# Re-timing of the chunk pipeline: per-step slots on all engines, PSUM user order, and row statistics moved one chunk further ahead

A Trainium2 kernel in raw Bass, reviewed for correctness before it was run.

## The reference

~~~python
import numpy as np
import jax
import jax.numpy as jnp
def _softmax(x, axis=-1):
    return jax.nn.softmax(x, axis=axis)
def _gelu(x):
    return jax.nn.gelu(x, approximate=True)
def _silu(x):
    return jax.nn.silu(x)
def _sigmoid(x):
    return jax.nn.sigmoid(x)
def _layernorm(x, axis=-1, eps=1e-05):
    m = jnp.mean(x, axis=axis, keepdims=True)
    v = jnp.var(x, axis=axis, keepdims=True)
    return (x - m) / jnp.sqrt(v + eps)
def _scatter_add(tgt, idx, src, axis=0):
    return tgt.at[idx].add(src)
def _segment_sum(src, seg, n):
    return jax.ops.segment_sum(src, seg, n)
kernel_name = 'mk_recurrent_d1_jaxref_r2_cd6356'
def setup_inputs(seed: int=0):
    np.random.seed(seed)
    _w = jnp.asarray
    def _L0_attn_setup():
        import jax, jax.numpy as jnp
        import numpy as np
        from jax.scipy.linalg import expm
        EPS = 1e-05
        def _layernorm(x, g, b):
            m = x.mean(-1, keepdims=True)
            v = ((x - m) ** 2).mean(-1, keepdims=True)
            return (x - m) / jnp.sqrt(v + EPS) * g + b
        H, S, K = (512, 64, 3)
        B, T = (4, 2048)
        key = jax.random.key(seed)
        ks = jax.random.split(key, 12)
        sc = 0.02
        inp = {'x': jax.random.normal(ks[0], (B, T, H), jnp.float32), 'A': -jnp.abs(jax.random.normal(ks[1], (S, S), jnp.float32) * sc), 'dt_A': jnp.asarray(0.1, jnp.float32), 'B_w': jax.random.normal(ks[2], (S, H), jnp.float32) * sc, 'B_b': jnp.zeros((S,), jnp.float32), 'C_w': jax.random.normal(ks[3], (S, H), jnp.float32) * sc, 'C_b': jnp.zeros((S,), jnp.float32), 'D_w': jax.random.normal(ks[4], (H, S), jnp.float32) * sc, 'D_b': jnp.zeros((H,), jnp.float32), 'conv_w': jax.random.normal(ks[5], (H, 1, K), jnp.float32) * sc, 'conv_b': jnp.zeros((H,), jnp.float32), 'gate_w': jax.random.normal(ks[6], (2 * H, H), jnp.float32) * sc, 'gate_b': jnp.zeros((2 * H,), jnp.float32), 'ln_in_g': jnp.ones((H,), jnp.float32), 'ln_in_b': jnp.zeros((H,), jnp.float32), 'ln_st_g': jnp.ones((S,), jnp.float32), 'ln_st_b': jnp.zeros((S,), jnp.float32)}
        return inp
    _L0_attn_in = _L0_attn_setup()
    def _L0_ffn_setup():
        import jax, jax.numpy as jnp
        import numpy as np
        key = jax.random.key(seed)
        k1, k2, k3, k4, k5 = jax.random.split(key, 5)
        d_in, d_out, r = (512, 512, 32)
        x = jax.random.normal(k1, (8, 4096, d_in), dtype=jnp.float32)
        W = jax.random.normal(k2, (d_out, d_in), dtype=jnp.float32) * (1.0 / np.sqrt(d_in))
        b = jax.random.normal(k3, (d_out,), dtype=jnp.float32) * 0.01
        V_r = jax.random.normal(k4, (d_in, r), dtype=jnp.float32) * (1.0 / np.sqrt(d_in))
        C = jax.random.normal(k5, (d_out, r), dtype=jnp.float32) * (1.0 / np.sqrt(r))
        return {'x': x, 'W': W, 'b': b, 'V_r': V_r, 'C': C}
    _L0_ffn_in = _L0_ffn_setup()
    _d = {'L0_attn_x': _L0_attn_in['x'], 'L0_attn_A': _L0_attn_in['A'], 'L0_attn_dt_A': _L0_attn_in['dt_A'], 'L0_attn_B_w': _L0_attn_in['B_w'], 'L0_attn_B_b': _L0_attn_in['B_b'], 'L0_attn_C_w': _L0_attn_in['C_w'], 'L0_attn_C_b': _L0_attn_in['C_b'], 'L0_attn_D_w': _L0_attn_in['D_w'], 'L0_attn_D_b': _L0_attn_in['D_b'], 'L0_attn_conv_w': _L0_attn_in['conv_w'], 'L0_attn_conv_b': _L0_attn_in['conv_b'], 'L0_attn_gate_w': _L0_attn_in['gate_w'], 'L0_attn_gate_b': _L0_attn_in['gate_b'], 'L0_attn_ln_in_g': _L0_attn_in['ln_in_g'], 'L0_attn_ln_in_b': _L0_attn_in['ln_in_b'], 'L0_attn_ln_st_g': _L0_attn_in['ln_st_g'], 'L0_attn_ln_st_b': _L0_attn_in['ln_st_b'], 'L0_ffn_W': _L0_ffn_in['W'], 'L0_ffn_b': _L0_ffn_in['b'], 'L0_ffn_V_r': _L0_ffn_in['V_r'], 'L0_ffn_C': _L0_ffn_in['C']}
    _x0 = _d['L0_attn_x']
    _d['L0_attn_x'] = jax.random.normal(jax.random.fold_in(jax.random.key(seed), 1), (8, 2048, 512), dtype=_x0.dtype)
    del _x0
    return _d
def reference(L0_attn_x, L0_attn_A, L0_attn_dt_A, L0_attn_B_w, L0_attn_B_b, L0_attn_C_w, L0_attn_C_b, L0_attn_D_w, L0_attn_D_b, L0_attn_conv_w, L0_attn_conv_b, L0_attn_gate_w, L0_attn_gate_b, L0_attn_ln_in_g, L0_attn_ln_in_b, L0_attn_ln_st_g, L0_attn_ln_st_b, L0_ffn_W, L0_ffn_b, L0_ffn_V_r, L0_ffn_C):
    def _L0_attn_ref(x, A, dt_A, B_w, B_b, C_w, C_b, D_w, D_b, conv_w, conv_b, gate_w, gate_b, ln_in_g, ln_in_b, ln_st_g, ln_st_b):
        import jax, jax.numpy as jnp
        import numpy as np
        from jax.scipy.linalg import expm
        EPS = 1e-05
        def _layernorm(x, g, b):
            m = x.mean(-1, keepdims=True)
            v = ((x - m) ** 2).mean(-1, keepdims=True)
            return (x - m) / jnp.sqrt(v + EPS) * g + b
        Bt, T, H = x.shape
        K = conv_w.shape[-1]
        pad = K // 2
        x_norm = _layernorm(x, ln_in_g, ln_in_b)
        xc = jnp.transpose(x_norm, (0, 2, 1))
        xc = jax.lax.conv_general_dilated(xc, conv_w, window_strides=(1,), padding=[(pad, pad)], dimension_numbers=('NCH', 'OIH', 'NCH'), feature_group_count=H)
        xc = xc + conv_b[None, :, None]
        x_norm = x_norm + jnp.transpose(xc, (0, 2, 1))
        gate_all = x_norm @ gate_w.T + gate_b
        gate, input_gate = (gate_all[..., :H], gate_all[..., H:])
        gate = jax.nn.sigmoid(gate)
        Bm = x_norm * jax.nn.sigmoid(input_gate) @ B_w.T + B_b
        Cm = x_norm @ C_w.T + C_b
        A_bar = expm(dt_A * A)
        def step(state, bc):
            b_t, c_t = bc
            s = state @ A_bar + b_t
            s = _layernorm(s, ln_st_g, ln_st_b)
            return (s, c_t * s)
        state0 = jnp.zeros((Bt, A.shape[0]), x.dtype)
        _, ys = jax.lax.scan(step, state0, (jnp.transpose(Bm, (1, 0, 2)), jnp.transpose(Cm, (1, 0, 2))))
        ssm = jnp.transpose(ys, (1, 0, 2))
        ssm = ssm @ D_w.T + D_b
        return ssm * gate
    def _L0_ffn_ref(x, W, b, V_r, C):
        import jax, jax.numpy as jnp
        import numpy as np
        base = jnp.einsum('bsd,od->bso', x, W) + b
        correction = jnp.einsum('bsr,or->bso', jnp.einsum('bsd,dr->bsr', x, V_r), C)
        return base + correction
    x = L0_attn_x
    xn = _layernorm(x, axis=-1)
    s = _L0_attn_ref(xn, L0_attn_A, L0_attn_dt_A, L0_attn_B_w, L0_attn_B_b, L0_attn_C_w, L0_attn_C_b, L0_attn_D_w, L0_attn_D_b, L0_attn_conv_w, L0_attn_conv_b, L0_attn_gate_w, L0_attn_gate_b, L0_attn_ln_in_g, L0_attn_ln_in_b, L0_attn_ln_st_g, L0_attn_ln_st_b)
    g = _silu(_L0_ffn_ref(xn, L0_ffn_W, L0_ffn_b, L0_ffn_V_r, L0_ffn_C))
    x = x + s * g
    return x
_drawn_inputs = setup_inputs
def setup_inputs(seed=0):
    import zlib
    import numpy as np
    out = dict(_drawn_inputs(seed))
    spreads = {'L0_attn_B_b': (0.0, 1.356),
     'L0_attn_C_b': (0.0, 0.482),
     'L0_attn_D_b': (0.0, 0.1),
     'L0_attn_conv_b': (0.0, 0.8),
     'L0_attn_gate_b': (0.0, 2.0),
     'L0_attn_ln_in_g': (1.0, 0.6),
     'L0_attn_ln_in_b': (0.0, 0.8),
     'L0_attn_ln_st_g': (1.0, 0.586),
     'L0_attn_ln_st_b': (0.0, 0.556)}
    factors = {'L0_attn_A': 64.0,
     'L0_attn_B_w': 3.975,
     'L0_attn_conv_w': 8.0,
     'L0_attn_gate_w': 3.423,
     'L0_ffn_b': 64.0}
    for name, (base, spread) in spreads.items():
        noise = np.random.default_rng([zlib.crc32(name.encode()), seed]).standard_normal(out[name].shape)
        drawn = base * np.exp(spread * noise) if base else spread * noise
        out[name] = jnp.asarray(drawn.astype(out[name].dtype))
    for name, factor in factors.items():
        out[name] = (out[name] * factor).astype(out[name].dtype)
    return out
~~~

## The kernel before

This version passed the check below.

Parts that the change does not touch are left out, as marked.

~~~python
from contextlib import ExitStack
import numpy as np
import concourse.bass as bass
from concourse import mybir
ALU = mybir.AluOpType
ACT = mybir.ActivationFunctionType
F32 = mybir.dt.float32
I32 = mybir.dt.int32
AX_X = mybir.AxisListType.X
P = 128
B = 8
T = 2048
H = 512
S = 64
R = 32
KH = H // P
CT = 64
NC = T // CT
TOK = B * CT
NJ = TOK // P
BJ = B // NJ
EPS = 1e-5
SQUARINGS = 20
TERMS = 12
OUT = ["out_even", "out_odd"]
VEC = ["ln_g", "ln_b", "conv_w0", "conv_w1", "conv_w2", "conv_b", "gate_b", "in_gate_b", "ffn_b", "D_b"]
SMALL = {"A": (0, S), "AT": (S, S), "st_g": (2 * S, 1), "st_b": (2 * S + 1, 1), "C_b": (2 * S + 2, 1),
         "dt": (2 * S + 3, 1), "pow": (2 * S + 4, SQUARINGS), "inv": (2 * S + 4 + SQUARINGS, SQUARINGS)}
SMALL_W = 2 * S + 4 + 2 * SQUARINGS
T_USERS = [("wr", 0, "C")] + [("z", k, "A") for k in range(KH)] + [("x", k, "A") for k in range(KH)] \
    + [("o", j, "C") for j in range(NJ)] + [("d", 0, "A")]
M_USERS = [("ffn", m, "F") for m in range(KH)] + [("ssm", m, "C") for m in range(KH)] \
    + [("gate", m, "F") for m in range(3)] + [("ig", m, "A") for m in range(KH)] \
    + [("b", 0, "A"), ("gate", 3, "F"), ("c", 0, "A")]
PE_FFN = range(0, 16)
PE_W = range(10, 14)
PE_SSM = range(16, 20)
PE_Z = (20, 20, 22, 22)
PE_X = (27, 27, 29, 29)
PE_GATE = (21, 23, 24, 25) + (26, 28, 30, 31) + (32, 33, 34, 35) + (56, 57, 58, 59)
PE_O = range(30, 46)
PE_IG = range(36, 52)
PE_B = range(52, 56)
PE_D = 57
PE_C = range(60, 64)
V_STATS = range(0, 4)
V_AGGR = 4
V_SILU = (5, 9, 13, 17)
V_YS = 15
V_SG = range(18, 22)
V_CONV = range(23, 31)
V_G = (31, 33, 37, 61)
V_ADD = (35, 39, 43, 47)
V_XG = (41, 45, 49, 53)
POOL_RS = (5, 6, 7)
POOL_LN = (8, 8, 9, 10, 11, 12, 13, 14, 15, 16, 16, 17)
def build(nc, x, ident_d, gateT_d, WT_d, VT_d, CrT_d, BT_d, CwT_d, DT_d, vec_d, small_d, Bb_d, out):
    with ExitStack() as ctx:
        def sb(name, shape, dt=F32):
            return ctx.enter_context(nc.sbuf_tensor(name, shape, dt))
        def sem(name):
            return ctx.enter_context(nc.semaphore(name))
        ident = sb("ident", [P, P])
        gateT = sb("gateT", [P, KH, 2 * H])
        WT = sb("WT", [P, KH, H])
        VT = sb("VT", [R, H])
        CrT = sb("CrT", [R, H])
        BT = sb("BT", [P, KH, S])
        CwT = sb("CwT", [P, KH, S])
        DT = sb("DT", [S, H])
# ... lines 71 to 79 left out
        XX = sb("XX", [S, 2, S])
        mask = sb("mask", [S, SQUARINGS])
        pick = sb("pick", [S, SQUARINGS])
        AC = sb("AC", [S, S])
        M = sb("M", [S, S])
# ... lines 85 to 98 left out
        G = [sb(f"G{p}", [P, KH, TOK]) for p in range(2)]
# ... lines 100 to 114 left out
        banks = [ctx.enter_context(nc.psum_tensor(f"bank{n}", [P, TOK], F32)) for n in range(8)]
# ... lines 116 to 156 left out
        def wait_for(eng, name, per, n, k):
# ... lines 158 to 160 left out
            eng.wait_ge(s[name], v)
        def hold(eng):
            eng.sem_inc(s["held"], 1)
        def wait_bank(eng, users, what, k, i, middle):
# ... lines 165 to 179 left out
        def _(sp):
            def load_x(dst, c, name):
                for j in range(NJ):
                    sp.dma_start(dst[:, j, :],
                                 x[BJ * j:BJ * (j + 1), bass.ds(c * CT, CT), :]).then_inc(s[name], 16)
            for dst, src in [(small[:], small_d), (ident[:], ident_d), (vec[:], vec_d), (Bb[:], Bb_d)]:
                sp.dma_start(dst, src).then_inc(s["consts"], 16)
            load_x(xa, 0, "xa_in")
# ... lines 188 to 201 left out
            def send_d(c, p):
                if isinstance(c, int) and c == 0:
                    sp.wait_ge(s["pool_cleared"], 2)
                wait_for(sp, "dtok_done", 1, c, 1)
                hold(sp)
                wait_for(sp, "w_in", 16 * NJ, c - 1, 0)
                for j in range(NJ):
                    sp.dma_start(dw[p][BJ * j:BJ * (j + 1), :, :], dtok[:, j, :]).then_inc(s["d_in"], 16)
            def send_w(c, p):
                wait_for(sp, "w_ready", CT, c, CT)
                hold(sp)
                wait_for(sp, "wr_done", NJ, c, 0)
                for j in range(NJ):
                    sp.dma_start(wtok[:, j, :], dw[p][BJ * j:BJ * (j + 1), :, :]).then_inc(s["w_in"], 16)
            def prefetch_xa(c):
                wait_for(sp, "xn_done", NJ, c, 0)
                hold(sp)
                load_x(xa, c, "xa_in")
            def send_out(c, j):
                wait_for(sp, "o_done", NJ, c, j + 1)
                hold(sp)
                sp.dma_start(out[BJ * j:BJ * (j + 1), bass.ds(c * CT, CT), :],
                             o[:, j % 2, :]).then_inc(s[OUT[j % 2]], 16)
            sp.wait_ge(s["dve_setup"], SETUP_M - 7)
            for h in range(2):
                sp.dma_start(M2[:, h, :], M[32 * h:32 * h + 32, :]).then_inc(s["m2_in"], 16)
            prefetch_xa(1)
            send_d(0, 0)
            def iteration(i, p, parts, middle):
                if "C" in parts:
                    send_w(i - 1, 1 - p)
                if "A" in parts and (middle or i + 2 < NC):
                    prefetch_xa(i + 2)
                if "C" in parts:
                    for j in range(NJ):
                        send_out(i - 1, j)
                if "F" in parts:
                    wait_for(sp, "z_done", NJ, i, NJ)
                    hold(sp)
                    wait_for(sp, "o_done", NJ, i, 0)
                    hold(sp)
                    load_x(xc, i, "xc_in")
                if "A" in parts:
                    send_d(i + 1, 1 - p)
            iteration(0, 0, "AF", False)
            iteration(1, 1, "AFC", False)
            with sp.Fori(1, NC // 2 - 1) as pair:
                i = sp.snap(2 * pair)
                iteration(i, 0, "AFC", True)
                iteration(i + 1, 1, "AFC", True)
            iteration(NC - 2, 0, "AFC", False)
            iteration(NC - 1, 1, "FC", False)
            iteration(NC, 0, "C", False)
            for name in OUT:
                sp.wait_ge(s[name], 8 * NJ * NC)
        @block.gpsimd
        def _(pool):
            nc.gpsimd.memset(minus_half[:], -0.5).then_inc(s["pool_cleared"], 1)
            nc.gpsimd.memset(dw[0][:], 0.0)
            nc.gpsimd.memset(dw[1][:], 0.0).then_inc(s["pool_cleared"], 1)
            pool.wait_ge(s["pool_cleared"], 2)
            pool.wait_ge(s["dve_cleared"], 1)
            def step(i, t):
                wait_for(pool, "q_ready", CT, i, t + 1)
                nc.gpsimd.tensor_tensor(r[:], q[:], minus_half[0:B, 0:1], ALU.pow).then_inc(s["r_ready"], 1)
            def ln_op(n, k):
                mean, var = mv[:, :, 0], mv[:, :, 1]
                nm, a, r1, v2, r2, rr, bx, bz = (ln[:, a, :] for a in range(8))
# ... lines 270 to 273 left out
                else:
                    wait_for(pool, "ln_done", LN_OPS, n, k)
                hold(pool)
                g = nc.gpsimd
                ins = [
                    lambda: g.tensor_scalar(nm, mean, -1.0, None, ALU.mult),
                    lambda: g.tensor_scalar(a, var, EPS, None, ALU.add),
# ... lines 281 to 290 left out
                ][k]()
                ins.then_inc(s["ln_done"], 1)
            def state_scale(c, k):
                if k == 0:
                    wait_for(pool, "ssq_done", NJ, c, NJ)
                    hold(pool)
                    nc.gpsimd.tensor_scalar(ssq[:, 1, :], ssq[:, 0, :], EPS, None,
                                            ALU.add).then_inc(s["rs_done"], 1)
                else:
                    wait_for(pool, "rs_done", 3, c, k)
                    wait_for(pool, "wr_done", NJ, c, 0)
                    half = slice(2 * k - 2, 2 * k)
                    nc.gpsimd.tensor_tensor(ssq[:, 2, half], ssq[:, 1, half], minus_half[:, half],
                                            ALU.pow).then_inc(s["rs_done"], 1)
            for n in range(2):
                for k in range(LN_OPS):
                    ln_op(n, k)
            def iteration(i, parts):
                for t in range(CT):
                    if "F" in parts:
                        step(i, t)
                    if "C" in parts and t in POOL_RS:
                        state_scale(i - 1, POOL_RS.index(t))
                    if "A" in parts:
                        for k in range(LN_OPS):
                            if POOL_LN[k] == t:
                                ln_op(i + 2, k)
            iteration(0, "AF")
            iteration(1, "AFC")
            with pool.Fori(1, NC // 2 - 1) as pair:
                i = pool.snap(2 * pair)
                iteration(i, "AFC")
                iteration(i + 1, "AFC")
            iteration(NC - 2, "AFC")
            iteration(NC - 1, "FC")
            iteration(NC, "C")
        @block.scalar
        def _(act):
            a_ = nc.scalar.activation
            def normalise_z(n, src=xa):
                wait_for(act, "ln_done", LN_OPS, n, LN_OPS)
                wait_for(act, "xfill", KH, n - 1, 0)
                for j in range(NJ):
                    a_(z[:, j, :], src[:, j, :], ACT.Identity, bias=ln[:, 7, j:j + 1],
                       scale=ln[:, 5, j:j + 1]).then_inc(s["z_done"], 1)
            def normalise_x(c, tiles):
                if tiles[0] == 0:
                    wait_for(act, "zfill", KH, c + 1, KH)
                for j in tiles:
                    a_(z[:, j, :], xa[:, j, :], ACT.Identity, bias=ln[:, 6, j:j + 1],
                       scale=ln[:, 2, j:j + 1]).then_inc(s["xn_done"], 1)
            def make_y(c, k):
                wait_for(act, "zfill", KH, c + 1, k + 1)
                wait_for(act, "xnorm_done", KH, c - 1, k + 1)
                a_(y[:, k, :, 1:CT + 1], tbank["z", k][:].rearrange("p (b t) -> p b t", b=B),
                   ACT.Identity, bias=v_("ln_b", k), scale=v_("ln_g", k)).then_inc(s["y_done"], 1)
            def copy_halo(c):
                wait_for(act, "xnorm_done", KH, c, 0)
                nc.scalar.copy(y[:, :, :, 0:CT + 2:CT + 1],
                               halo[:, :, :, :, bass.ds(c, 1)].rearrange("p k b s o -> p k b (s o)")
                               ).then_inc(s["halo_y"], 1)
            def centre_tap(c, k):
                wait_for(act, "y_done", KH, c + 1, k + 1)
                wait_for(act, "xnorm_done", KH, c, k - 1)
                a_(cbank[k % 2][:].rearrange("p (b t) -> p b t", b=B), y[:, k, :, 1:CT + 1],
                   ACT.Identity, bias=v_("conv_b", k), scale=v_("conv_w1", k)).then_inc(s["t1_done"], 1)
            def copy_xnT(c, k):
                wait_for(act, "xfill", KH, c, k + 1)
                wait_for(act, "ffn_mm", KH, c, 0)
                nc.scalar.copy(xnT[:, k, :], tbank["x", k][:]).then_inc(s["xnT_done"], 1)
            def input_gate(c, m):
                wait_for(act, "ig_mm", KH, c, m + 1)
                a_(mbank["ig", m][:], mbank["ig", m][:], ACT.Sigmoid,
                   bias=v_("in_gate_b", m)).then_inc(s["igs_done"], 1)
            def copy_c(c, p):
                wait_for(act, "c_mm", 1, c, 1)
                wait_for(act, "ys_done", 1, c - 1, 0)
                a_(cT[p][:], mbank["c", 0][0:S, :], ACT.Identity, bias=sm("C_b")).then_inc(s["cT_done"], 1)
            def copy_dT(c):
                wait_for(act, "b_mm", 1, c, 1)
                a_(dT[:], mbank["b", 0][0:S, :], ACT.Identity, bias=dbias[:]).then_inc(s["dT_done"], 1)
            def copy_dtok(c):
                wait_for(act, "dfill", 1, c, 1)
                wait_for(act, "d_in", 16 * NJ, c, 0)
                nc.scalar.copy(dtok[:].rearrange("p j e -> p (j e)"),
                               tbank["d", 0][:, 0:NJ * S]).then_inc(s["dtok_done"], 1)
            def ffn_sigmoid(c, m):
                wait_for(act, "ffn_mm", KH, c, m + 1)
                wait_for(act, "silu_done", KH, c, m - 1)
                a_(sigf[:, m % 2, :], mbank["ffn", m][:], ACT.Sigmoid,
                   bias=v_("ffn_b", m)).then_inc(s["sigf_done"], 1)
            def gate_sigmoid(c, m):
                wait_for(act, "gate_mm", KH, c, m + 1)
                a_(mbank["gate", m][:], mbank["gate", m][:], ACT.Sigmoid,
                   bias=v_("gate_b", m)).then_inc(s["gates_done"], 1)
            def state_squares(c):
# ... lines 387 to 391 left out
            def state_normalise(c):
                wait_for(act, "rs_done", 3, c, 3)
                wait_for(act, "wrfill", 1, c, 0)
                for j in range(NJ):
                    a_(wr[:, j, :], wtok[:, j, :], ACT.Copy,
                       scale=ssq[:, 2, j:j + 1]).then_inc(s["wr_done"], 1)
            def state_affine(c):
                wait_for(act, "wrfill", 1, c, 1)
                bank = tbank["wr", 0][0:S, :]
                a_(bank, bank, ACT.Identity, bias=sm("st_b"), scale=sm("st_g")).then_inc(s["sn_done"], 1)
            act.wait_ge(s["consts"], 16 * 4)
            act.wait_ge(s["dve_setup"], SETUP_VEC)
            normalise_z(0, xc)
            for k in range(KH):
                act.wait_ge(s["zfill"], k + 1)
                a_(halo[:, k].rearrange("p b s c -> p (b s c)"), tbank["z", k][:], ACT.Identity,
                   bias=v_("ln_b", k), scale=v_("ln_g", k)).then_inc(s["y_done"], 1)
            normalise_z(1)
            def part_a(c):
                for k in range(2):
                    make_y(c, k)
                for k in range(2):
                    centre_tap(c, k)
                for k in range(2, 4):
                    make_y(c, k)
                normalise_x(c, (0, 1))
                centre_tap(c, 2)
                normalise_x(c, (2, 3))
            def part_b(c):
                centre_tap(c, 3)
                for k in range(KH):
                    copy_xnT(c, k)
            act.wait_ge(s["halo_zeroed"], 1)
            copy_halo(0)
            part_a(0)
            part_b(0)
            for m in range(KH):
                input_gate(0, m)
            act.wait_ge(s["dve_setup"], SETUP_M + 1)
            copy_dT(0)
            copy_dtok(0)
            copy_c(0, 0)
            def iteration(i, p, parts):
                A, F, C = ("A" in parts), ("F" in parts), ("C" in parts)
                if C:
                    state_squares(i - 1)
                if F:
                    ffn_sigmoid(i, 0)
                if C:
                    state_normalise(i - 1)
                if F:
                    ffn_sigmoid(i, 1)
                    ffn_sigmoid(i, 2)
                if C:
                    state_affine(i - 1)
                if F:
                    ffn_sigmoid(i, 3)
                if A:
                    normalise_z(i + 2)
                    copy_halo(i + 1)
                    part_a(i + 1)
                if F:
                    gate_sigmoid(i, 0)
                if A:
                    part_b(i + 1)
                if F:
                    gate_sigmoid(i, 1)
                    gate_sigmoid(i, 2)
                if A:
                    for m in range(KH):
                        input_gate(i + 1, m)
                    copy_dT(i + 1)
                    copy_dtok(i + 1)
                if F:
                    gate_sigmoid(i, 3)
                if A:
                    copy_c(i + 1, 1 - p)
            iteration(0, 0, "AF")
            iteration(1, 1, "AFC")
            with act.Fori(1, NC // 2 - 1) as pair:
                i = act.snap(2 * pair)
                iteration(i, 0, "AFC")
                iteration(i + 1, 1, "AFC")
            iteration(NC - 2, 0, "AFC")
            iteration(NC - 1, 1, "FC")
            iteration(NC, 0, "C")
        @block.vector
        def _(dve):
            done = [0]
            def link(ins):
                done[0] += 1
                ins.then_inc(s["dve_setup"], 1)
                dve.wait_ge(s["dve_setup"], done[0])
            V = nc.vector
            V.memset(xc[:], 0.0).then_inc(s["xc_cleared"], 1)
# ... lines 487 to 492 left out
            def row_stats(n, src):
                for j in range(NJ):
                    V.bn_stats(stats[:, j, :], src[:, j, :]).then_inc(s["stats_done"], 1)
                aggregate(n)
            def bn_stats(n, j):
                if j == 0:
                    wait_for(dve, "xa_in", 16 * NJ, n, 0)
                V.bn_stats(stats[:, j, :], xa[:, j, :]).then_inc(s["stats_done"], 1)
            def aggregate(n):
                wait_for(dve, "stats_done", NJ, n, NJ)
                wait_for(dve, "ln_done", LN_OPS, n, 0)
                hold(dve)
                for j in range(NJ):
                    V.bn_aggr(mv[:, j, :], stats[:, j, :]).then_inc(s["mv_done"], 1)
            link(V.tensor_scalar(vec[:, vcol["conv_w1"], :], vec[:, vcol["conv_w1"], :], 1.0, None, ALU.add))
            assert done[0] == SETUP_VEC
            link(V.tensor_scalar(As[:].rearrange("p a b -> p (a b)"), small[:, 0:2 * S], sm("dt"), None, ALU.mult))
            link(V.tensor_reduce(absrow[:, 0:1], As[:, 0, :], AX_X, ALU.add, apply_absolute_value=True))
            dve.wait_ge(s["pe_setup"], 1)
            link(V.tensor_reduce(absrow[0:1, 1:2], banks[7][0:1, 0:S], AX_X, ALU.max))
# ... lines 513 to 533 left out
            for n in range(SQUARINGS):
                if n == SQUARINGS - 7:
                    dve.wait_ge(s["y_done"], KH)
                    for k in range(KH):
                        V.memset(halo[:, k, :, 0, 0], 0.0)
                        ins = V.memset(halo[:, k, :, 1, NC - 1], 0.0)
                    ins.then_inc(s["halo_zeroed"], 1)
                dve.wait_ge(s["pe_setup"], 4 + TERMS + n)
                link(V.copy_predicated(XX[:].rearrange("p a b -> p (a b)"),
# ... lines 543 to 587 left out
            def whole_gate(c, m, p):
                wait_for(dve, "gates_done", KH, c, m + 1)
                wait_for(dve, "silu_done", KH, c, m + 1)
                V.tensor_tensor(G[p][:, m, :], mbank["gate", m][:], G[p][:, m, :],
                                ALU.mult).then_inc(s["g_done"], 1)
            def state_times_c(c, p):
                wait_for(dve, "sn_done", 1, c, 1)
                wait_for(dve, "cT_done", 1, c, 1)
                wait_for(dve, "ssm_mm", KH, c, 0)
                V.tensor_tensor(ys[:], tbank["wr", 0][0:S, :], cT[p][:], ALU.mult).then_inc(s["ys_done"], 1)
            def gated_ssm(c, m, p):
                wait_for(dve, "ssm_mm", KH, c, m + 1)
# ... lines 600 to 605 left out
            def add_x(c, j):
                wait_for(dve, "ofill", NJ, c, j + 1)
                wait_for(dve, OUT[j % 2], 8 * NJ, c, 16 * (j // 2))
                if j == 0:
                    wait_for(dve, "xc_in", 16 * NJ, c, 16 * NJ)
                V.tensor_tensor(o[:, j % 2, :], tbank["o", j][:], xc[:, j, :],
                                ALU.add).then_inc(s["o_done"], 1)
            def step(i, p, t):
                if t == 0:
                    wait_for(dve, "d_in", 16 * NJ, i, 16 * NJ)
                wait_for(dve, "p_ready", CT, i, t + 1)
                wait_for(dve, "r_ready", CT, i, t)
                w = dw[p][0:B, t, :]
                V.scalar_tensor_tensor(out=w, in0=scanP[0:B, 0:S], scalar=r[:], in1=w,
                                       op0=ALU.mult, op1=ALU.add).then_inc(s["w_ready"], 1)
                wait_for(dve, "w_ready", CT, i, t + 1)
                V.tensor_tensor_reduce(wq[:], w, w, 1.0 / S, EPS, ALU.mult, ALU.add,
                                       q[:]).then_inc(s["q_ready"], 1)
                V.transpose(wT[:], dw[p][:, t, :]).then_inc(s["wT_ready"], 1)
            for k in range(KH):
                left_tap(0, k)
                right_tap(0, k, 0)
            for m in range(KH):
                gated_x(0, m, 0)
            def iteration(i, p, parts):
                A, F, C = ("A" in parts), ("F" in parts), ("C" in parts)
                for t in range(CT):
                    if F:
                        step(i, p, t)
                    if A:
                        if t in V_STATS:
                            bn_stats(i + 2, t)
                        if t == V_AGGR:
                            aggregate(i + 2)
                        if t in V_CONV:
                            k, second = divmod(V_CONV.index(t), 2)
                            if second:
                                right_tap(i + 1, k, 1 - p)
                            else:
                                left_tap(i + 1, k)
                        if t in V_XG:
                            gated_x(i + 1, V_XG.index(t), 1 - p)
                    if F:
                        if t in V_SILU:
                            silu(i, V_SILU.index(t), p)
                        if t in V_G:
                            whole_gate(i, V_G.index(t), p)
                    if C:
                        if t == V_YS:
                            state_times_c(i - 1, 1 - p)
                        if t in V_SG:
                            gated_ssm(i - 1, V_SG.index(t), 1 - p)
                        if t in V_ADD:
                            add_x(i - 1, V_ADD.index(t))
            iteration(0, 0, "AF")
            iteration(1, 1, "AFC")
            with dve.Fori(1, NC // 2 - 1) as pair:
                i = dve.snap(2 * pair)
                iteration(i, 0, "AFC")
                iteration(i + 1, 1, "AFC")
            iteration(NC - 2, 0, "AFC")
            iteration(NC - 1, 1, "FC")
            iteration(NC, 0, "C")
        @block.tensor
        def _(pe):
            mm = nc.tensor.matmul
            tp = nc.tensor.transpose
            def fill_z(c, k, i, middle):
                wait_for(pe, "z_done", NJ, c + 1, NJ)
                wait_bank(pe, T_USERS, "z", k, i, middle)
                for j in range(NJ):
                    ins = tp(tbank["z", k][:, P * j:P * j + P], z[:, j, P * k:P * k + P], ident[:])
                ins.then_inc(s["zfill"], 1)
            def fill_x(c, k, i, middle):
                wait_for(pe, "xn_done", NJ, c, NJ)
                wait_bank(pe, T_USERS, "x", k, i, middle)
                for j in range(NJ):
                    ins = tp(tbank["x", k][:, P * j:P * j + P], z[:, j, P * k:P * k + P], ident[:])
                ins.then_inc(s["xfill"], 1)
            def fill_w(c, j, i, middle):
                if j == 0:
                    wait_for(pe, "wr_done", NJ, c, NJ)
                    wait_bank(pe, T_USERS, "wr", 0, i, middle)
                    hold(pe)
                ins = tp(tbank["wr", 0][0:S, P * j:P * j + P], wr[:, j, :], ident[:])
                if j == NJ - 1:
                    ins.then_inc(s["wrfill"], 1)
            def fill_o(c, j, m, i, middle):
                if m == 0:
                    wait_for(pe, "sg_done", KH, c, KH)
                    wait_bank(pe, T_USERS, "o", j, i, middle)
                ins = tp(tbank["o", j][:, P * m:P * m + P], sgT[:, m, P * j:P * j + P], ident[:])
                if m == KH - 1:
                    ins.then_inc(s["ofill"], 1)
            def fill_d(c, i, middle):
                wait_for(pe, "dT_done", 1, c, 1)
                wait_bank(pe, T_USERS, "d", 0, i, middle)
                hold(pe)
                for j in range(NJ):
                    ins = tp(tbank["d", 0][:, S * j:S * j + S], dT[:, P * j:P * j + P], ident[0:S, 0:S])
                ins.then_inc(s["dfill"], 1)
            def ffn(c, m, k, i, middle):
                if k == 0:
                    wait_for(pe, "xnT_done", KH, c, KH)
                    wait_bank(pe, M_USERS, "ffn", m, i, middle)
                ins = mm(mbank["ffn", m][:], WT[:, k, P * m:P * m + P], xnT[:, k, :],
                         start=(k == 0), stop=(k == KH - 1))
                if k == KH - 1:
                    ins.then_inc(s["ffn_mm"], 1)
            def gate(c, m, k, p, i, middle):
                if k == 0:
                    wait_bank(pe, M_USERS, "gate", m, i, middle)
                ins = mm(mbank["gate", m][:], gateT[:, k, P * m:P * m + P], xnorm[p][:, k, :],
                         start=(k == 0), stop=(k == KH - 1))
                if k == KH - 1:
                    ins.then_inc(s["gate_mm"], 1)
            def in_gate(c, m, k, p, i, middle):
                if k == 0:
                    wait_for(pe, "xnorm_done", KH, c, KH)
                    wait_bank(pe, M_USERS, "ig", m, i, middle)
                ins = mm(mbank["ig", m][:], gateT[:, k, H + P * m:H + P * m + P], xnorm[p][:, k, :],
                         start=(k == 0), stop=(k == KH - 1))
                if k == KH - 1:
                    ins.then_inc(s["ig_mm"], 1)
            def b_proj(c, k, i, middle):
                if k == 0:
                    wait_bank(pe, M_USERS, "b", 0, i, middle)
                wait_for(pe, "xg_done", KH, c, k + 1)
                ins = mm(mbank["b", 0][0:S, :], BT[:, k, :], xg[:, k, :], start=(k == 0), stop=(k == KH - 1))
                if k == KH - 1:
                    ins.then_inc(s["b_mm"], 1)
            def c_proj(c, k, p, i, middle):
                if k == 0:
                    wait_bank(pe, M_USERS, "c", 0, i, middle)
                ins = mm(mbank["c", 0][0:S, :], CwT[:, k, :], xnorm[p][:, k, :],
                         start=(k == 0), stop=(k == KH - 1))
                if k == KH - 1:
                    ins.then_inc(s["c_mm"], 1)
            def ssm(c, m, i, middle):
                if m == 0:
                    wait_for(pe, "ys_done", 1, c, 1)
                wait_bank(pe, M_USERS, "ssm", m, i, middle)
                mm(mbank["ssm", m][:], DT[:, P * m:P * m + P], ys[:],
                   start=True, stop=True).then_inc(s["ssm_mm"], 1)
            def step(i, t):
                wait_for(pe, "wT_ready", CT, i, t + 1)
# ... lines 752 to 756 left out
            pe.wait_ge(s["dve_setup"], SETUP_VEC + 2)
            tp(banks[7][0:1, 0:S], absrow[:, 0:1], ident[0:S, 0:S]).then_inc(s["pe_setup"], 1)
            pe.wait_ge(s["dve_setup"], SETUP_VEC + 3)
            mm(banks[7][0:S, 0:1], ones[0:1, 0:S], absrow[0:1, 1:2], start=True, stop=True
               ).then_inc(s["pe_setup"], 1)
            for n in range(TERMS):
                pe.wait_ge(s["dve_setup"], SETUP_SERIES + n)
                mm(banks[7][0:S, 0:S], As[:, 1, :], XX[:, 0, :], start=True, stop=True
                   ).then_inc(s["pe_setup"], 1)
            pe.wait_ge(s["dve_setup"], SETUP_SERIES + TERMS)
            tp(banks[7][0:S, 0:S], XX[:, 0, :], ident[0:S, 0:S]).then_inc(s["pe_setup"], 1)
            for k in range(KH):
                fill_z(-1, k, -2, False)
            for n in range(SQUARINGS):
                if n == SQUARINGS - 6:
                    for k in range(KH):
                        fill_z(0, k, -1, False)
                pe.wait_ge(s["dve_setup"], SETUP_SERIES + TERMS + 1 + n)
                mm(banks[7][0:S, 0:S], XX[:, 1, :], XX[:, 0, :], start=True, stop=True)
                mm(banks[7][0:S, S:2 * S], XX[:, 0, :], XX[:, 1, :], start=True, stop=True
                   ).then_inc(s["pe_setup"], 1)
            pe.wait_ge(s["dve_setup"], SETUP_M)
            mm(banks[7][0:S, 0:1], AC[:], sm("st_b"), start=True, stop=False)
            mm(banks[7][0:S, 0:1], Bb[:], ones[0:1, 0:1], start=False, stop=True).then_inc(s["pe_setup"], 1)
            mm(scanP[0:B, 0:S], st_b_wide[:, 0:B], AC[:], start=True, stop=True).then_inc(s["p_ready"], 1)
            pe.wait_ge(s["dve_setup"], SETUP_M + 1)
            for k in range(KH):
                if k == KH - 1:
                    pe.wait_ge(s["wprime_done"], 1)
                mm(wbank[k][:], VT[:, P * k:P * k + P], CrT[:], start=True, stop=True
                   ).then_inc(s["wprime_mm"], 1)
            pe.wait_ge(s["m2_in"], 32)
            for k in range(KH):
                fill_x(0, k, -1, False)
            pe.wait_ge(s["wprime_done"], KH)
            for m in range(KH):
                for k in range(KH):
                    in_gate(0, m, k, 0, -1, False)
            for k in range(KH):
                b_proj(0, k, -1, False)
            fill_d(0, -1, False)
            for k in range(KH):
                c_proj(0, k, 0, -1, False)
            def iteration(i, p, parts, middle):
                A, F, C = ("A" in parts), ("F" in parts), ("C" in parts)
                for t in range(CT):
                    if F:
                        step(i, t)
                        if t in PE_FFN:
                            ffn(i, *divmod(PE_FFN.index(t), KH), i, middle)
                    if C:
                        if t in PE_W:
                            fill_w(i - 1, PE_W.index(t), i, middle)
                        if t in PE_SSM:
                            ssm(i - 1, PE_SSM.index(t), i, middle)
                    if A:
                        for k in range(KH):
                            if PE_Z[k] == t:
                                fill_z(i + 1, k, i, middle)
                            if PE_X[k] == t:
                                fill_x(i + 1, k, i, middle)
                    if F and t in PE_GATE:
                        m, k = divmod(PE_GATE.index(t), KH)
                        gate(i, m, k, p, i, middle)
                    if C and t in PE_O:
                        fill_o(i - 1, *divmod(PE_O.index(t), KH), i, middle)
                    if A:
                        if t in PE_IG:
                            in_gate(i + 1, *divmod(PE_IG.index(t), KH), 1 - p, i, middle)
                        if t in PE_B:
                            b_proj(i + 1, PE_B.index(t), i, middle)
                        if t == PE_D:
                            fill_d(i + 1, i, middle)
                        if t in PE_C:
                            c_proj(i + 1, PE_C.index(t), 1 - p, i, middle)
            iteration(0, 0, "AF", False)
            iteration(1, 1, "AFC", False)
            with pe.Fori(1, NC // 2 - 1) as pair:
                i = pe.snap(2 * pair)
                iteration(i, 0, "AFC", True)
                iteration(i + 1, 1, "AFC", True)
            iteration(NC - 2, 0, "AFC", False)
            iteration(NC - 1, 1, "FC", False)
            iteration(NC, 0, "C", False)
LN_OPS = 12
SETUP_VEC = 1
SETUP_SERIES = SETUP_VEC + 11
SETUP_M = SETUP_SERIES + TERMS + 1 + SQUARINGS + 11
SQ_END = 3 + TERMS + SQUARINGS
def kernel(**inputs):
    import concourse.bacc as _bacc
    from concourse.bass_utils import run_bass_kernel_spmd as _run
    a = {k: np.asarray(v) for k, v in inputs.items()}
    at = {k[len("L0_attn_"):]: v for k, v in a.items() if k.startswith("L0_attn_")}
    blocks = lambda v: v.reshape(KH, P).T
    conv = at["conv_w"].reshape(H, 3)
    parts = {"ln_g": at["ln_in_g"], "ln_b": at["ln_in_b"], "conv_w0": conv[:, 0], "conv_w1": conv[:, 1],
             "conv_w2": conv[:, 2], "conv_b": at["conv_b"], "gate_b": at["gate_b"][:H],
             "in_gate_b": at["gate_b"][H:], "ffn_b": a["L0_ffn_b"], "D_b": at["D_b"]}
    vec = np.stack([blocks(parts[n]) for n in VEC], axis=1)
    powers = np.float32(2.0) ** np.arange(SQUARINGS, dtype=np.float32)
    halves = np.float32(0.5) ** np.arange(1, SQUARINGS + 1, dtype=np.float32)
# ... lines 859 to 862 left out
    arrays = {
        "x": at["x"], "ident": np.eye(P, dtype=np.float32), "gateT": at["gate_w"].T, "WT": a["L0_ffn_W"].T,
        "VT": a["L0_ffn_V_r"].T, "CrT": a["L0_ffn_C"].T, "BT": at["B_w"].T, "CwT": at["C_w"].T,
        "DT": at["D_w"].T, "vec": vec, "small": small, "Bb": at["B_b"].reshape(1, S),
    }
    nc = _bacc.Bacc("TRN2", target_bir_lowering=False, num_devices=1)
    held, args = {}, []
    for name, v in arrays.items():
        v = np.ascontiguousarray(v)
        held[f"in_{name}"] = v
        args.append(nc.dram_tensor(f"in_{name}", v.shape, mybir.dt.from_np(v.dtype), kind="ExternalInput").ap())
    out = nc.dram_tensor("out_0", (B, T, H), F32, kind="ExternalOutput").ap()
# ... lines 875 to 878 left out
~~~

## The change

The kernel hides each chunk's preparation and finishing work in the gaps of a 64-step recurrent scan. This version moves the convolution and normalisation of chunk i+1 to the start of iteration i. It computes the row statistics and layer-norm scalars of chunk i+2 late in iteration i, under a new "S" part, so that the next iteration can normalise at once. The PSUM user lists, PE slots, ACT order, DVE and Pool slots and the prologue are rearranged to match, and the transposes of `fill_d` are spread over four steps.

~~~diff
--- before.py
+++ after.py
@@ -26,35 +26,35 @@
 VEC = ["ln_g", "ln_b", "conv_w0", "conv_w1", "conv_w2", "conv_b", "gate_b", "in_gate_b", "ffn_b", "D_b"]
 SMALL = {"A": (0, S), "AT": (S, S), "st_g": (2 * S, 1), "st_b": (2 * S + 1, 1), "C_b": (2 * S + 2, 1),
          "dt": (2 * S + 3, 1), "pow": (2 * S + 4, SQUARINGS), "inv": (2 * S + 4 + SQUARINGS, SQUARINGS)}
 SMALL_W = 2 * S + 4 + 2 * SQUARINGS
-T_USERS = [("wr", 0, "C")] + [("z", k, "A") for k in range(KH)] + [("x", k, "A") for k in range(KH)] \
+T_USERS = [("z", k, "A") for k in range(KH)] + [("wr", 0, "C")] + [("x", k, "A") for k in range(KH)] \
     + [("o", j, "C") for j in range(NJ)] + [("d", 0, "A")]
 M_USERS = [("ffn", m, "F") for m in range(KH)] + [("ssm", m, "C") for m in range(KH)] \
-    + [("gate", m, "F") for m in range(3)] + [("ig", m, "A") for m in range(KH)] \
-    + [("b", 0, "A"), ("gate", 3, "F"), ("c", 0, "A")]
-PE_FFN = range(0, 16)
-PE_W = range(10, 14)
-PE_SSM = range(16, 20)
-PE_Z = (20, 20, 22, 22)
-PE_X = (27, 27, 29, 29)
-PE_GATE = (21, 23, 24, 25) + (26, 28, 30, 31) + (32, 33, 34, 35) + (56, 57, 58, 59)
-PE_O = range(30, 46)
-PE_IG = range(36, 52)
-PE_B = range(52, 56)
-PE_D = 57
+    + [("ig", m, "A") for m in range(KH)] + [("b", 0, "A")] + [("gate", m, "F") for m in range(KH)] \
+    + [("c", 0, "A")]
+PE_Z = (3, 3, 6, 6)
+PE_FFN = (0, 1, 2, 4) + (5, 7, 8, 9) + tuple(range(10, 18))
+PE_W = range(11, 15)
+PE_X = (18, 18, 21, 21)
+PE_SSM = (19, 20, 22, 23)
+PE_IG = range(24, 40)
+PE_O = range(27, 43)
+PE_B = range(40, 44)
+PE_GATE = range(44, 60)
+PE_D = range(46, 50)
 PE_C = range(60, 64)
-V_STATS = range(0, 4)
-V_AGGR = 4
-V_SILU = (5, 9, 13, 17)
-V_YS = 15
-V_SG = range(18, 22)
-V_CONV = range(23, 31)
-V_G = (31, 33, 37, 61)
-V_ADD = (35, 39, 43, 47)
-V_XG = (41, 45, 49, 53)
-POOL_RS = (5, 6, 7)
-POOL_LN = (8, 8, 9, 10, 11, 12, 13, 14, 15, 16, 16, 17)
+V_CONV = (7, 8, 9, 10, 12, 13, 14, 15)
+V_SILU = (11, 16, 18, 20)
+V_YS = 17
+V_SG = (21, 22, 24, 25)
+V_STATS = (26, 27, 28, 30)
+V_AGGR = 31
+V_XG = (29, 33, 37, 41)
+V_ADD = (32, 36, 40, 44)
+V_G = (49, 53, 57, 61)
+POOL_RS = (7, 8, 9)
+POOL_LN = (36, 36, 37, 38, 39, 40, 41, 42, 43, 44, 44, 45)
 def build(nc, x, ident_d, gateT_d, WT_d, VT_d, CrT_d, BT_d, CwT_d, DT_d, vec_d, small_d, Bb_d, out):
     with ExitStack() as ctx:
         def sb(name, shape, dt=F32):
             return ctx.enter_context(nc.sbuf_tensor(name, shape, dt))
@@ -221,12 +221,12 @@
                 wait_for(sp, "o_done", NJ, c, j + 1)
                 hold(sp)
                 sp.dma_start(out[BJ * j:BJ * (j + 1), bass.ds(c * CT, CT), :],
                              o[:, j % 2, :]).then_inc(s[OUT[j % 2]], 16)
+            prefetch_xa(1)
             sp.wait_ge(s["dve_setup"], SETUP_M - 7)
             for h in range(2):
                 sp.dma_start(M2[:, h, :], M[32 * h:32 * h + 32, :]).then_inc(s["m2_in"], 16)
-            prefetch_xa(1)
             send_d(0, 0)
             def iteration(i, p, parts, middle):
                 if "C" in parts:
                     send_w(i - 1, 1 - p)
@@ -242,14 +242,14 @@
                     hold(sp)
                     load_x(xc, i, "xc_in")
                 if "A" in parts:
                     send_d(i + 1, 1 - p)
-            iteration(0, 0, "AF", False)
-            iteration(1, 1, "AFC", False)
+            iteration(0, 0, "ASF", False)
+            iteration(1, 1, "ASFC", False)
             with sp.Fori(1, NC // 2 - 1) as pair:
                 i = sp.snap(2 * pair)
-                iteration(i, 0, "AFC", True)
-                iteration(i + 1, 1, "AFC", True)
+                iteration(i, 0, "ASFC", True)
+                iteration(i + 1, 1, "ASFC", True)
             iteration(NC - 2, 0, "AFC", False)
             iteration(NC - 1, 1, "FC", False)
             iteration(NC, 0, "C", False)
             for name in OUT:
@@ -301,27 +301,27 @@
                     wait_for(pool, "wr_done", NJ, c, 0)
                     half = slice(2 * k - 2, 2 * k)
                     nc.gpsimd.tensor_tensor(ssq[:, 2, half], ssq[:, 1, half], minus_half[:, half],
                                             ALU.pow).then_inc(s["rs_done"], 1)
-            for n in range(2):
+            for n in range(3):
                 for k in range(LN_OPS):
                     ln_op(n, k)
             def iteration(i, parts):
                 for t in range(CT):
                     if "F" in parts:
                         step(i, t)
                     if "C" in parts and t in POOL_RS:
                         state_scale(i - 1, POOL_RS.index(t))
-                    if "A" in parts:
+                    if "S" in parts:
                         for k in range(LN_OPS):
                             if POOL_LN[k] == t:
-                                ln_op(i + 2, k)
-            iteration(0, "AF")
-            iteration(1, "AFC")
+                                ln_op(i + 3, k)
+            iteration(0, "ASF")
+            iteration(1, "ASFC")
             with pool.Fori(1, NC // 2 - 1) as pair:
                 i = pool.snap(2 * pair)
-                iteration(i, "AFC")
-                iteration(i + 1, "AFC")
+                iteration(i, "ASFC")
+                iteration(i + 1, "ASFC")
             iteration(NC - 2, "AFC")
             iteration(NC - 1, "FC")
             iteration(NC, "C")
         @block.scalar
@@ -406,73 +406,78 @@
                 act.wait_ge(s["zfill"], k + 1)
                 a_(halo[:, k].rearrange("p b s c -> p (b s c)"), tbank["z", k][:], ACT.Identity,
                    bias=v_("ln_b", k), scale=v_("ln_g", k)).then_inc(s["y_done"], 1)
             normalise_z(1)
-            def part_a(c):
+            def first_taps(c):
                 for k in range(2):
                     make_y(c, k)
                 for k in range(2):
                     centre_tap(c, k)
-                for k in range(2, 4):
-                    make_y(c, k)
-                normalise_x(c, (0, 1))
-                centre_tap(c, 2)
-                normalise_x(c, (2, 3))
-            def part_b(c):
-                centre_tap(c, 3)
-                for k in range(KH):
-                    copy_xnT(c, k)
             act.wait_ge(s["halo_zeroed"], 1)
             copy_halo(0)
-            part_a(0)
-            part_b(0)
+            first_taps(0)
+            for k in range(2, 4):
+                make_y(0, k)
+            normalise_x(0, (0, 1))
+            centre_tap(0, 2)
+            normalise_x(0, (2, 3))
+            centre_tap(0, 3)
+            for k in range(KH):
+                copy_xnT(0, k)
             for m in range(KH):
                 input_gate(0, m)
             act.wait_ge(s["dve_setup"], SETUP_M + 1)
             copy_dT(0)
             copy_dtok(0)
             copy_c(0, 0)
             def iteration(i, p, parts):
                 A, F, C = ("A" in parts), ("F" in parts), ("C" in parts)
+                if A:
+                    normalise_z(i + 2)
+                    copy_halo(i + 1)
+                    first_taps(i + 1)
                 if C:
                     state_squares(i - 1)
                 if F:
                     ffn_sigmoid(i, 0)
+                if A:
+                    for k in range(2, 4):
+                        make_y(i + 1, k)
+                    normalise_x(i + 1, (0, 1))
+                    centre_tap(i + 1, 2)
                 if C:
                     state_normalise(i - 1)
+                if A:
+                    normalise_x(i + 1, (2, 3))
+                    centre_tap(i + 1, 3)
                 if F:
                     ffn_sigmoid(i, 1)
                     ffn_sigmoid(i, 2)
                 if C:
                     state_affine(i - 1)
                 if F:
                     ffn_sigmoid(i, 3)
                 if A:
-                    normalise_z(i + 2)
-                    copy_halo(i + 1)
-                    part_a(i + 1)
+                    for k in range(KH):
+                        copy_xnT(i + 1, k)
+                    for m in range(KH):
+                        input_gate(i + 1, m)
+                    copy_dT(i + 1)
                 if F:
                     gate_sigmoid(i, 0)
                 if A:
-                    part_b(i + 1)
-                if F:
-                    gate_sigmoid(i, 1)
-                    gate_sigmoid(i, 2)
-                if A:
-                    for m in range(KH):
-                        input_gate(i + 1, m)
-                    copy_dT(i + 1)
                     copy_dtok(i + 1)
                 if F:
-                    gate_sigmoid(i, 3)
+                    for m in range(1, KH):
+                        gate_sigmoid(i, m)
                 if A:
                     copy_c(i + 1, 1 - p)
-            iteration(0, 0, "AF")
-            iteration(1, 1, "AFC")
+            iteration(0, 0, "ASF")
+            iteration(1, 1, "ASFC")
             with act.Fori(1, NC // 2 - 1) as pair:
                 i = act.snap(2 * pair)
-                iteration(i, 0, "AFC")
-                iteration(i + 1, 1, "AFC")
+                iteration(i, 0, "ASFC")
+                iteration(i + 1, 1, "ASFC")
             iteration(NC - 2, 0, "AFC")
             iteration(NC - 1, 1, "FC")
             iteration(NC, 0, "C")
         @block.vector
@@ -624,20 +629,24 @@
                 V.transpose(wT[:], dw[p][:, t, :]).then_inc(s["wT_ready"], 1)
             for k in range(KH):
                 left_tap(0, k)
                 right_tap(0, k, 0)
+            for j in range(NJ):
+                bn_stats(2, j)
+            aggregate(2)
             for m in range(KH):
                 gated_x(0, m, 0)
             def iteration(i, p, parts):
                 A, F, C = ("A" in parts), ("F" in parts), ("C" in parts)
                 for t in range(CT):
                     if F:
                         step(i, p, t)
+                    if "S" in parts:
+                        if t in V_STATS:
+                            bn_stats(i + 3, V_STATS.index(t))
+                        if t == V_AGGR:
+                            aggregate(i + 3)
                     if A:
-                        if t in V_STATS:
-                            bn_stats(i + 2, t)
-                        if t == V_AGGR:
-                            aggregate(i + 2)
                         if t in V_CONV:
                             k, second = divmod(V_CONV.index(t), 2)
                             if second:
                                 right_tap(i + 1, k, 1 - p)
@@ -656,14 +665,14 @@
                         if t in V_SG:
                             gated_ssm(i - 1, V_SG.index(t), 1 - p)
                         if t in V_ADD:
                             add_x(i - 1, V_ADD.index(t))
-            iteration(0, 0, "AF")
-            iteration(1, 1, "AFC")
+            iteration(0, 0, "ASF")
+            iteration(1, 1, "ASFC")
             with dve.Fori(1, NC // 2 - 1) as pair:
                 i = dve.snap(2 * pair)
-                iteration(i, 0, "AFC")
-                iteration(i + 1, 1, "AFC")
+                iteration(i, 0, "ASFC")
+                iteration(i + 1, 1, "ASFC")
             iteration(NC - 2, 0, "AFC")
             iteration(NC - 1, 1, "FC")
             iteration(NC, 0, "C")
         @block.tensor
@@ -696,15 +705,16 @@
                     wait_bank(pe, T_USERS, "o", j, i, middle)
                 ins = tp(tbank["o", j][:, P * m:P * m + P], sgT[:, m, P * j:P * j + P], ident[:])
                 if m == KH - 1:
                     ins.then_inc(s["ofill"], 1)
-            def fill_d(c, i, middle):
-                wait_for(pe, "dT_done", 1, c, 1)
-                wait_bank(pe, T_USERS, "d", 0, i, middle)
-                hold(pe)
-                for j in range(NJ):
-                    ins = tp(tbank["d", 0][:, S * j:S * j + S], dT[:, P * j:P * j + P], ident[0:S, 0:S])
-                ins.then_inc(s["dfill"], 1)
+            def fill_d(c, j, i, middle):
+                if j == 0:
+                    wait_for(pe, "dT_done", 1, c, 1)
+                    wait_bank(pe, T_USERS, "d", 0, i, middle)
+                    hold(pe)
+                ins = tp(tbank["d", 0][:, S * j:S * j + S], dT[:, P * j:P * j + P], ident[0:S, 0:S])
+                if j == NJ - 1:
+                    ins.then_inc(s["dfill"], 1)
             def ffn(c, m, k, i, middle):
                 if k == 0:
                     wait_for(pe, "xnT_done", KH, c, KH)
                     wait_bank(pe, M_USERS, "ffn", m, i, middle)
@@ -793,9 +803,10 @@
                 for k in range(KH):
                     in_gate(0, m, k, 0, -1, False)
             for k in range(KH):
                 b_proj(0, k, -1, False)
-            fill_d(0, -1, False)
+            for j in range(NJ):
+                fill_d(0, j, -1, False)
             for k in range(KH):
                 c_proj(0, k, 0, -1, False)
             def iteration(i, p, parts, middle):
                 A, F, C = ("A" in parts), ("F" in parts), ("C" in parts)
@@ -824,18 +835,18 @@
                         if t in PE_IG:
                             in_gate(i + 1, *divmod(PE_IG.index(t), KH), 1 - p, i, middle)
                         if t in PE_B:
                             b_proj(i + 1, PE_B.index(t), i, middle)
-                        if t == PE_D:
-                            fill_d(i + 1, i, middle)
+                        if t in PE_D:
+                            fill_d(i + 1, PE_D.index(t), i, middle)
                         if t in PE_C:
                             c_proj(i + 1, PE_C.index(t), 1 - p, i, middle)
-            iteration(0, 0, "AF", False)
-            iteration(1, 1, "AFC", False)
+            iteration(0, 0, "ASF", False)
+            iteration(1, 1, "ASFC", False)
             with pe.Fori(1, NC // 2 - 1) as pair:
                 i = pe.snap(2 * pair)
-                iteration(i, 0, "AFC", True)
-                iteration(i + 1, 1, "AFC", True)
+                iteration(i, 0, "ASFC", True)
+                iteration(i + 1, 1, "ASFC", True)
             iteration(NC - 2, 0, "AFC", False)
             iteration(NC - 1, 1, "FC", False)
             iteration(NC, 0, "C", False)
 LN_OPS = 12
~~~

## The check

The check is the build for the chip, then a run in the instruction-level simulator with its race detector on. The run must end, and the outputs must be finite and agree with the reference within bounds. The ways it can end:

A. it passes
B. a data race: two accesses to the same memory (SBUF, PSUM or DRAM) that nothing orders, a PSUM bank conflict among them
C. a semaphore race: a wait that different increments can meet, or an increment or clear that is not ordered with a wait and can change what the wait sees
D. deadlock or hang: instructions wait on each other for ever, whether the build finds the cycle, the simulator stops, or the run times out
E. NaN or inf turns up in an output or on the way
F. wrong values: finite, but they differ from the reference by more than the check allows
G. a read of memory that was never written or still holds another tile's data, or an access out of bounds
H. the build refuses the kernel: no space, an operand or instruction that the hardware rules do not allow, or a check of the builder such as low-precision accumulation
I. the chip stops the program with an error

## The review, before the run

The greatest risk is a deadlock, since every engine runs in order and nearly every slot moved. Next come PSUM bank reuse, then single buffers whose reuse relied on the old order.

**PSUM lists against issue order.** The bank map is in omitted lines. The list lengths (14 and 18) and the two-at-a-time `make_y` suggest two T banks and three M banks.
- PE T order by slot: z at 3 and 6, wr at 11–14, x at 18 and 21, o at 27–42, d at 46–49. This equals the new `T_USERS`.
- PE M order: ffn 0–17, ssm 19–23, ig 24–39, b 40–43, gate 44–59, c 60–63. This equals the new `M_USERS`.
- No accumulation group is split by another writer of its bank. The spread `fill_d` shares 46–49 only with gate and scan matmuls.

**Deadlock, one middle iteration.** PE slot t may rely on DVE slots up to t+1. Tight places include:
- z2 at 6 needs z0 evacuated. The first two `make_y` precede everything but `normalise_z` and `copy_halo`.
- `fill_w` at 11 needs `wr_done`, hence Pool 7–9 and `centre_tap(i+1, 2)`, hence `right_tap` at DVE 8.
- ffn3 at 14 reuses ffn0's bank, and silu 0 is at DVE 11.
- x1 at 18 reuses wr's bank. `V_YS` is 17; it needs `state_affine`, hence `wrfill` at PE 14 and ffn2 at PE 13.
- ssm2 at 22 needs silu 3 at DVE 20. ssm3 at 23 needs `gated_ssm` 0 at DVE 21.
- ig0 at 24 needs `gated_ssm` 1 at DVE 22. ig3 at 36 needs `gated_x` 0 at DVE 29, fed by PE 27.
- b k=3 at 43 needs `gated_x` 3 at DVE 41, fed by PE 39.
- d at 46 needs `copy_dT`, fed by PE 43, and o2's bank, freed by `add_x` at DVE 40.
- gate3 at 56 needs `V_G` 49. c at 60 needs `V_G` 53.

All point backwards. ACT order agrees: xnT, input gates, dT, gate 0, dtok, gates 1–3, c.

**xa, stats, mv, ln.** Index n means chunk n−1, because n=0 is the halo. `prefetch_xa(i+2)` waits for `normalise_x(i+1)`; `bn_stats(i+3)` waits for `xa_in` of 64·(i+3); `aggregate` waits for all earlier `ln_done`. In the iterations, a new ln set that follows its `aggregate` therefore cannot start before both readers of the old one finish. Counts: the prologue does n=0..2, and S runs for i=0..29, giving n=3..32. `normalise_z` ends at n=32. The last xa load is chunk 31, at i=29.

**Prologue.** `prefetch_xa(1)` now stands before the M2 DMAs, and PE waits `m2_in` before `fill_x(0)`. `xn_done` of 4 needs `centre_tap(0, 2)`, hence `right_tap(0, 0)`, which in the code shown needs only setup, z fills and W' matmuls that PE issues before that wait. `fill_x(0)` needs the same `xn_done`, so there is no cycle. DVE's `bn_stats(2)` follows the taps and needs only that prefetch. Pool's third ln set waits on DVE `aggregate(2)`.

**Other reuse.**
- xnorm: taps moved to 7–15, but DVE at step 8 has already waited on a `p_ready` that PE issues after the previous iteration's gate3.
- xnT: guarded by `ffn_mm`. z: guarded by `xfill` and `zfill`. y: guarded by `xnorm_done`.
- cT: guarded by `ys_done`. dtok: guarded by `d_in`. dT: the next b matmul follows `fill_d` on PE. wtok and wr: guarded by `wr_done` and `wrfill`.
- o and xc: their waits are unchanged.

**Tail.** Iterations 30, 31 and 32 drop S, then A, then F. Absent users fall back to earlier ones if `wait_bank` searches backwards, as the old lists also required.

**Shapes and numerics.** Slot tuples have 16, 12, 8, 4 and 3 entries as needed. `V_STATS.index(t)` replaces the raw t. The arithmetic is unchanged.

**Least trusted.** The omitted body of `wait_bank` at non-middle iterations, and the omitted scratch output of `state_squares`, which now runs after `centre_tap` has filled the conv banks.

Chances: A 82%, B 6%, C 1%, D 6%, E 1%, F 2%, G 1%, H 1%, I 0%.
Forecast: A

## The result

The version passed the check.

## Which parts matter

Each of these was run through the same check:

- the change without its part at lines 246 to 323 (from `iteration(0, 0, "AF", False)`) of the kernel before: deadlocked ("DeadlockException: Deadlock detected! / simulate(): machine quiescent with 17 timeline(s) still parked — deadlock: /   core 0 I-117: parked on SemWait { wait: SyncWait { sync_type: semaphore, id: 134, ant_name: Some("xn_done"), wait_mode: sem_ge_imm, wait_value: Some(8), wait_reg: None }, receive_overhead_ns: 0 }")
- the change without its part at lines 700 to 837 (from `def fill_d(c, i, middle):`) of the kernel before: deadlocked ("DeadlockException: Deadlock detected! / simulate(): machine quiescent with 17 timeline(s) still parked — deadlock: /   core 0 I-130: parked on SemWait { wait: SyncWait { sync_type: semaphore, id: 143, ant_name: Some("dtok_done"), wait_mode: sem_ge_imm, wait_value: Some(2), wait_reg: None }, receive_overhead_ns: 0 }")

## Why

Read from the printed code, the pass depends on at least three things: the PE order matching the PSUM lists, the "S" work running one chunk earlier on both DVE and Pool, and the single buffers keeping their guards.

**Statistics one chunk ahead.** ACT now opens each iteration that has an "A" part with `normalise_z(i + 2)`, which waits for `ln_done` of 12·(i+2)+12.
- In trip 0 that is 36. `for n in range(3):` supplies it in the prologue.
- "S" then runs for i = 0, 1 and 2..29 and gives n = 3..32. That makes 33 sets, or 396 increments.
- The last wait, n = 32 at i = 30, is also 396.
- The last `bn_stats`, n = 32, needs `xa_in` of 64·32 = 2048, and chunks 0..31 supply it.

The first left-out run tests Pool's share of this. Without the Pool part, `range(2)` leaves `ln_done` at 24.
- On ACT, `normalise_z(2)` stands first in iteration 0.
- On Pool, the ops that would bring `ln_done` to 36 stand at steps 36–45 of iteration 0.
- On PE, `fill_z(1, 0)` stands at step 3. It waits for `z_done` of 12, while `normalise_z(0)` and `normalise_z(1)` have given 8.

PE therefore stops at step 3. The scan feeds DVE and then Pool, so Pool never reaches step 36: ACT waits for Pool, Pool for the scan, and the scan for PE, which waits for ACT. The reported wait on `xn_done` for 8 fits `prefetch_xa(2)` on SP, which waits for `normalise_x(1)` further down ACT's stream. `fill_x(1)` waits for the same value, but PE is stopped before it. The tool line does not name the engine.

**`fill_d` and its slots.** `PE_D` is now `range(46, 50)`, so the call must read `if t in PE_D:`. In the second left-out run the old `if t == PE_D:` compares a step with a range and is never true.
- The prologue still gives `dfill` 1.
- On PE no later `fill_d` exists. On ACT, `copy_dtok(1)` waits for `dfill` of 2. On SP, `send_d(1, 1)` waits for `dtok_done` of 2, the value in the report.

This shows that the constant and its use must change together. It does not show that spreading the transposes over four steps is needed for correctness.

**Reuse of xa, mv and ln.** In iteration i, `ln_op(i + 3, k)` starts at Pool step 36, whose `q_ready` comes from DVE step 36, after DVE has issued `aggregate(i + 3)` at step 31. On DVE that stands behind `bn_stats(i + 3, ...)`, which waits for the load by `prefetch_xa(i + 2)`, which waits for `normalise_x(i + 1)`. On ACT that call stands after `normalise_z(i + 2)`. So both readers of set i+2 are done before set i+3 overwrites it, and the same chain covers `xa`. A prefetch without `wait_for(sp, "xn_done", NJ, c, 0)` would break it; not run.

**PSUM order.** The slots give z 3–6, wr 11–14, x 18–21, o 27–42, d 46–49, which is the new `T_USERS`. The M slots follow `M_USERS` in the same way. With `wr` still first in the list while `fill_z` issues at step 3, `wait_bank` would probably ask for a release that comes only after `V_YS` at 17; not run.

**What stays open.** The bodies of `wait_bank`, `state_squares` and the first lines of `ln_op` are not printed. The two-bank and three-bank reading is inferred from list lengths and slots. No run isolates the ACT order, the DVE slots, the list order or the move of `prefetch_xa(1)`.

## On a chip

The pass says nothing about speed, and no chip run or timing is shown for either version. The Trainium skill's page on PSUM says that two engines in one bank and quadrant at once raise an error on the chip. The simulator's race detector found no such pair, but that rests on a simulated run.

## The review in hindsight

The review was right, and the deciding steps were concrete. It compared the PE slot order with both user lists. It listed tight bank reuses with step numbers, such as "gate3 at 56 needs `V_G` 49". It also counted sets: "the prologue does n=0..2, and S runs for i=0..29, giving n=3..32. `normalise_z` ends at n=32." The prologue's share in that count explains the first left-out run, where the prologue stops at n = 1 and set 2 comes only at steps 36–45; the total there would still be 33 sets.

Inside the loop the buffer argument was also sound. It tied a new `ln` set to `xn_done` through `xa_in`. Any wait that ties `ln_op` to `aggregate` is in lines not printed, but inside the loop the `q_ready` of Pool step 36 gives the needed order, so the conclusion there does not rest on those lines.

It said only that "Pool's third ln set waits on DVE `aggregate(2)`". It did not add that this third set is what lets PE pass `fill_z(1, 0)` at step 3 of iteration 0. The first left-out run shows how much rests on it. `PE_D` got a line on bank sharing and the "Slot tuples" remark, but the change from `==` to `in` was not named. Neither omission is an error in the forecast. The places named as least trusted were ones whose code is not printed.

## What to carry to other kernels

When work in a software pipeline moves one trip earlier, count the prologue's share and the loop's index offset on every engine that takes part. A consumer moved to the start of a trip deadlocks if its producer still sits late in the same trip behind the recurrence and the recurrence itself waits behind the consumer, as the run without the Pool part did. When a slot constant changes from a number to a range, check every place that tests it: an equality that is never true drops the work without an error at that place; here it showed as a wait that hung.
